# A change to a kernel

A Trainium2 kernel in raw Bass. Each change is traced through the code before it is run; then its result is given, and at the end why.

## The inputs

From the reference program:

~~~python
kernel_name = 'mk_macaron_d1_jaxref_r8_ac37a9'
_drawn_inputs = setup_inputs
def setup_inputs(seed: int=0):
    np.random.seed(seed)
    _w = jnp.asarray
    def _L0_attn_setup():
        import jax, jax.numpy as jnp
        import numpy as np
        D_MODEL = 128
        NUM_HEADS = 16
        D_K = D_MODEL // NUM_HEADS
        BATCH, SEQ = (2, 256)
        key = jax.random.key(seed)
        k = jax.random.split(key, 5)
        std = np.sqrt(2.0 / (D_MODEL + D_MODEL)).astype(np.float32)
        return {'x': jax.random.normal(k[0], (BATCH, SEQ, D_MODEL), dtype=jnp.float32), 'WQ': jax.random.normal(k[1], (D_MODEL, D_MODEL), dtype=jnp.float32) * std, 'WK': jax.random.normal(k[2], (D_MODEL, D_MODEL), dtype=jnp.float32) * std, 'WV': jax.random.normal(k[3], (D_MODEL, D_MODEL), dtype=jnp.float32) * std, 'WO': jax.random.normal(k[4], (D_MODEL, D_MODEL), dtype=jnp.float32) * std}
    _L0_attn_in = _L0_attn_setup()
    def _L0_ffn_setup():
        import jax, jax.numpy as jnp
        import numpy as np
        B, T, D, H, E, TOPK = (2, 256, 128, 256, 8, 2)
        key = jax.random.key(seed)
        ks = jax.random.split(key, 5)
        s_in = 1.0 / np.sqrt(D)
        s_hid = 1.0 / np.sqrt(H)
        return {'x': jax.random.normal(ks[0], (B, T, D), dtype=jnp.float32), 'gate_w': jax.random.normal(ks[1], (E, D), dtype=jnp.float32) * s_in, 'w1': jax.random.normal(ks[2], (E, H, D), dtype=jnp.float32) * s_in, 'w2': jax.random.normal(ks[3], (E, D, H), dtype=jnp.float32) * s_hid, 'w3': jax.random.normal(ks[4], (E, H, D), dtype=jnp.float32) * s_in}
    _L0_ffn_in = _L0_ffn_setup()
    _d = {'L0_attn_x': _L0_attn_in['x'], 'L0_attn_WQ': _L0_attn_in['WQ'], 'L0_attn_WK': _L0_attn_in['WK'], 'L0_attn_WV': _L0_attn_in['WV'], 'L0_attn_WO': _L0_attn_in['WO'], 'L0_ffn_gate_w': _L0_ffn_in['gate_w'], 'L0_ffn_w1': _L0_ffn_in['w1'], 'L0_ffn_w2': _L0_ffn_in['w2'], 'L0_ffn_w3': _L0_ffn_in['w3']}
    _x0 = _d['L0_attn_x']
    _d['L0_attn_x'] = jax.random.normal(jax.random.fold_in(jax.random.key(seed), 1), (16, 256, 128), dtype=_x0.dtype)
    del _x0
    return _d
def setup_inputs(seed=0):
    import zlib
    import numpy as np
    out = dict(_drawn_inputs(seed))
    spreads = {}
    factors = {}
    for name, (base, spread) in spreads.items():
        noise = np.random.default_rng([zlib.crc32(name.encode()), seed]).standard_normal(out[name].shape)
        drawn = base * np.exp(spread * noise) if base else spread * noise
        out[name] = jnp.asarray(drawn.astype(out[name].dtype))
    for name, factor in factors.items():
        out[name] = (out[name] * factor).astype(out[name].dtype)
    return out
~~~

## The kernel

This version passes the check below. Parts that the changes do not touch are left out, as marked.

~~~python
from contextlib import ExitStack
import numpy as np
import concourse.bass as bass
from concourse import mybir
F32 = mybir.dt.float32
F16 = mybir.dt.float16
BF16 = mybir.dt.bfloat16
I32 = mybir.dt.int32
ALU = mybir.AluOpType
ACT = mybir.ActivationFunctionType
AX = mybir.AxisListType
P = 128
D = 128
SEQ = 256
HEADS, DK = 16, 8
E, HID = 8, 256
TILES = 4
GTOK = TILES * P
# ... lines 19 to 21 left out
PAIRS = 8
HALF = 64
WSCALE = 256.0
EPS = 1e-5
NEG = -1.0e30
MLIMIT = 60000.0
SM_SCALE = DK ** -0.5
SLOTS = 256
# ... lines 30 to 33 left out
SETS, SECOND = 4, 2
# ... lines 35 to 37 left out
NT = tuple((2 * n * P + E * (SLOTS - 1)) // SLOTS for n in RT)
# ... lines 39 to 41 left out
Y_TILE = tuple(sum(NT[:s]) for s in range(SETS))
Y_SECOND = Y_TILE[SECOND]
Y_DENSE = (0, E * BLOCKS[0])
U_TILE = tuple(y + E * BLOCKS[0] for y in Y_TILE)
U_SECOND = U_TILE[SECOND]
U_DENSE = (0, E * BLOCKS[0] + sum(NT))
U_END = U_DENSE[1] + E * BLOCKS[1]
T_DENSE = (0, BLOCKS[0])
A_TILE = tuple(sum(RT[:s]) for s in range(SETS))
D_H = 2
D_HID = 4
D_Y = 2
D_IO = 4
D_YG = 4
D_XT = 6
D_YW = 2
D_S = 1
D_ST = 1
D_PT = 4
D_O = 1
def freed(n):
    return n + 1
def done(n, depth=0):
    return n + 1 + depth
def build_macaron(nc, x_in, w_up1, w_up3, w_down, w_small, out, batches):
    groups = batches * SEQ // GTOK
    assert groups == GROUPS and batches == 2 * GROUPS
    rows = [n * SLOTS for n in NT]
    sorted_x = [nc.dram_tensor(f"sorted_x{k}", (rows[k], 2 * D), F16, kind="Internal").ap() for k in range(SETS)]
    qk_rows = [nc.dram_tensor(f"qk_rows{k}", (P, 4, GTOK), F16, kind="Internal").ap() for k in range(2)]
    sorted_y = [nc.dram_tensor(f"sorted_y{k}", (rows[k], D), F32, kind="Internal").ap() for k in range(SETS)]
    ctx = ExitStack()
    with ctx:
        def sb(name, shape, dt):
            return ctx.enter_context(nc.sbuf_tensor(name, shape, dt))
        def sem(name):
            return ctx.enter_context(nc.semaphore(name))
        X = sb("X", [P, groups * TILES * D], F32)
        w1h = sb("w1h", [P, E * HID], F16)
        w1l = sb("w1l", [P, E * HID], F16)
        w3h = sb("w3h", [P, E * HID], F16)
        w3l = sb("w3l", [P, E * HID], F16)
        w2h = sb("w2h", [P, CHUNKS * D], F16)
        w2l = sb("w2l", [P, CHUNKS * D], F16)
        NSMALL = 4 * D + E
        wsh = sb("wsh", [P, NSMALL], F16)
        wsl = sb("wsl", [P, NSMALL], F16)
        wsmall_f = sb("wsmall_f", [P, NSMALL], F32)
# ... lines 90 to 97 stand in the diff
        zeros = sb("zeros", [P, 2 * D], F16)
        ones_h = sb("ones_h", [P, 2 * D], F16)
        value_row = sb("value_row", [P, 2 * D // 32, 32], F32)
        bounds = sb("bounds", [P, E, ETILES], F32)
        before = sb("before", [P, E, E], F32)
        tile_no = sb("tile_no", [P, NTMAX, E - 1], F32)
        stats = sb("stats", [P, TILES, 6], F32)
        meanvar = sb("meanvar", [P, TILES, 2], F32)
        var_eps = sb("var_eps", [P, TILES], F32)
        minus_half = sb("minus_half", [P, TILES], F32)
        rstd = sb("rstd", [P, TILES], F32)
        xn = sb("xn", [P, TILES, D], F32)
        xh = sb("xh", [P, 2, GTOK], F16)
        xl = sb("xl", [P, 2, GTOK], F16)
        r_stats = sb("r_stats", [P, GROUPS, TILES, 6], F32)
        r_meanvar = sb("r_meanvar", [P, GROUPS, TILES, 2], F32)
        r_var_eps = sb("r_var_eps", [P, GROUPS, TILES], F32)
        r_rstd = sb("r_rstd", [P, GROUPS, TILES], F32)
        r_shift = sb("r_shift", [P, GROUPS, TILES], F32)
        r_xn = sb("r_xn", [P, 2, TILES, D], F32)
        warm = sb("warm", [P, 2], F32)
        xs = sb("xs", [P, ALL, 2 * D], F16)
        xth = sb("xth", [P, 2, 2, GTOK], F16)
        logit = sb("logit", [P, ALL, E], F32)
        masked = sb("masked", [P, ALL, E], F32)
        score = sb("score", [P, ALL, E], F32)
        hot1 = sb("hot1", [P, ALL, E], F32)
        hot2 = sb("hot2", [P, ALL, E], F32)
        comb = sb("comb", [P, max(DT), E], F32)
        top = sb("top", [P, 6, ALL], F32)
        chosen = sb("chosen", [P, RTMAX + 1, E], BF16)
        over = sb("over", [P, E, ETILES], F32)
        ntiles = sb("ntiles", [P, E], F32)
        shares = sb("shares", [P, E, E], F32)
        start = sb("start", [P, E], F32)
        passed = sb("passed", [P, NTMAX, E - 1], F32)
        expert = sb("expert", [P, NTMAX], F32)
        woffset = sb("woffset", [P, SETS, NTMAX + 1], I32)
        place = sb("place", [P, RTMAX, E], F32)
        rowf = sb("rowf", [P, 2, RTMAX], F32)
        row = sb("row", [P, SETS, 2, RTMAX], I32)
        weight = sb("weight", [P, 2, 2, ALL], F32)
        yg = sb("yg", [P, D_YG, 2, D], F32)
        qksplit = sb("qksplit", [P, 2, 4, GTOK], F16)
        zc = sb("zc", [P, 2, 2, PAIRS, GTOK], F16)
# ... lines 143 to 146 left out
        negmax_t = sb("negmax_t", [P, 2, SEQ], F16)
        pt_flat = sb("pt", [P, D_PT * 3 * 512], F32)
        pt = pt_flat[:, :].rearrange("p (a b) -> p a b", a=D_PT)
        ot = sb("ot", [P, 2, HG, SEQ], F32)
        rden = sb("rden", [P, 2, HEADS], F32)
        on = sb("on", [P, 2, D], F32)
        oh = sb("oh", [P, SEQ], F16)
        ol = sb("ol", [P, SEQ], F16)
        wstage = zc[:, :, :, :, :].rearrange("p a b c d -> p (a b c d)").bitcast(F32)[:, 0:12 * 512]\
            .rearrange("p (k n) -> p k n", n=512)
        taken = [0]
        def part_of(n, shape, dt=F16):
            size = n * int(np.prod(shape)) // (1 if dt is F32 else 2)
# ... lines 160 to 162 left out
            if dt is not F32:
# ... lines 164 to 176 left out
        bank = ctx.enter_context(nc.psum_tensor("bank", [P, 8, 512], F32))
        B_H1, B_H3, B_T = 0, 2, 5
        B_Y = 4, 7
        B_S, B_ST, B_O = 0, 2, 5
# ... lines 181 to 193 left out
        consts = sem("consts")
# ... lines 195 to 222 left out
        r_rstd_done = sem("r_rstd_done")
        r_shift_made = sem("r_shift_made")
        r_scaled = sem("r_scaled")
        r_xn_first = sem("r_xn_first")
        r_xn_done = sem("r_xn_done")
        xs_hi = sem("xs_hi")
        xs_lo = sem("xs_lo")
        gate_step = sem("gate_step")
        gate_diff = sem("gate_diff")
        gate_tanh = sem("gate_tanh")
        hot_done = sem("hot_done")
        rows_done = sem("rows_done")
        tiles_done = sem("tiles_done")
        zeroed = [sem(f"zeroed{k}") for k in range(SETS)]
        scattered = [sem(f"scattered{k}") for k in range(SETS)]
        xt_loaded = [sem(f"xt_loaded{k}") for k in range(2 * D_XT)]
        y_stored = [sem(f"y_stored{k}") for k in range(D_IO)]
        gathered = [sem(f"gathered{k}") for k in range(D_YG)]
        x_sum = sem("x_sum")
        s_ready = sem("s_ready")
        s_reduced = sem("s_reduced")
        m_combined = sem("m_combined")
        clamp_done = sem("clamp_done")
        m_placed = sem("m_placed")
        st_ready = sem("st_ready")
        exp_done = sem("exp_done")
        pv_done = sem("pv_done")
        o_copied = sem("o_copied")
        m1_ready = sem("m1_ready")
        m1_freed = sem("m1_freed")
        oh_done = sem("oh_done")
        ol_done = sem("ol_done")
        rden_done = sem("rden_done")
        on_done = sem("on_done")
        x_attn = sem("x_attn")
        qk_stored = sem("qk_stored")
        zc_done = [sem("zc_done0"), sem("zc_done1")]
        vaug_set = sem("vaug_set")
        zc_set = sem("zc_set")
        out_done = sem("out_done")
        held = sem("held")
        def hold(eng, what, value):
            eng.wait_ge(what, value)
            eng.sem_inc(held, 1)
        def no_use(eng, use, count):
            if count is m1_freed:
# ... lines 269 to 275 stand in the diff
        ROUTED = FIRST
        assert batches == FIRST + 6
        def m0_route(g):
            return M0_ATT + (6 * g + 15 if g < 4 else (40, 43, 45, 48)[g - 4])
        M0_SUMS = 0, 1, M0_ATT + 37, M0_ATT + 47
        def m0_use(g, which=0):
            if g < 2 or g == 2 and which < 3:
                return M0_ATT + 4 * g + which
            if g == groups - 1:
                return M0_ATT + (36, 38, 39, 42)[which]
            return M0_ATT + 6 * g - 6 + which + (2 if which == 3 else 0)
        def y_place(s, i):
            k = Y_TILE[s] + i
            return k % D_IO, k // D_IO
        def stores(s, y):
            return (sum(NT[:s + 1]) + D_IO - 1 - y) // D_IO
        def x_place(s, i):
            k = Y_TILE[s] + i - (Y_SECOND if s >= SECOND else 0)
            ring, first = (xt_second, D_XT) if s >= SECOND else (xt_first, 0)
            return ring[:, k % D_XT], xt_loaded[first + k % D_XT], k // D_XT
        def tile_before(s, i):
            k = Y_TILE[s] + i - D_XT
            return None if k < (Y_SECOND if s >= SECOND else 0) else k + U_TILE[0]
        def block_end(k):
            p = 1 if k >= T_DENSE[1] else 0
            return U_DENSE[p] + E * (k - T_DENSE[p]) + E - 1
        EARLY = 2 * TILES
        ADD_STEPS = RT[1] // 2
        GATHERS = ([(0, t, k) for t in range(RT[0]) for k in range(2)],
                   [(s, t, k) for s in (2, 3) for t in range(RT[s]) for k in range(2)])
        def gather_unit(p, d):
            return U_TILE[3] + 2 + 9 * d // 13 if p else U_TILE[1] + 2 + 7 * d // 10
        assert gather_unit(0, 2 * EARLY - 1) + 2 * LAG < U_SECOND
        assert gather_unit(0, len(GATHERS[0]) - 1) < U_SECOND
        assert gather_unit(1, len(GATHERS[1]) - 1) + LAG < U_END
        def add_units(b):
            return [(1, 2 * b + v) for v in (0, 1)]
        def b_ok(b):
            return not isinstance(b, int) or b < batches
        def G_ok(g):
            return not isinstance(g, int) or g < groups
        AHEAD = 4
        def score_bank(b, q, u):
            k = AHEAD + u
            seq, pos = (b + 1, q + 1) if k < PAIRS else (b + 2, q + 2)
            return None if isinstance(seq, int) and seq >= batches else (seq, pos, k % PAIRS)
        def score_banks(n):
            return B_S if n % 2 == 0 else B_ST
# ... lines 324 to 329 left out
        def _(sp):
# ... lines 331 to 337 left out
            def fill(k):
                sp.dma_start(sorted_x[k].rearrange("(t p) d -> p t d", p=P),
                             zeros[:, :].unsqueeze(1).broadcast_to([P, rows[k] // P, 2 * D])).then_inc(zeroed[k], 16)
            sp.wait_ge(consts, 1)
            fill(0)
# ... lines 343 to 346 left out
            fill(1)
# ... lines 348 to 351 left out
            def blank_keys():
                sp.wait_ge(w_lo, 13)
                for par in range(2):
                    for side, what in ((0, zeros), (1, ones_h)):
                        sp.dma_start(zc[:, par, side].rearrange("p a b -> p (a b)").rearrange("p (n c) -> p n c", c=2 * D),
                                     what[:, :].unsqueeze(1).broadcast_to([P, 16, 2 * D])).then_inc(zc_set, 16)
            sp.wait_ge(consts, 18)
            blank_values()
            blank_keys()
            def load(s, i):
                x, loaded, _ = x_place(s, i)
                if tile_before(s, i) is not None:
# ... lines 364 to 370 left out
            def keep_products(g, par):
# ... lines 372 to 375 left out
                sp.dma_start(qk_rows[par], qksplit[:, par]).then_inc(qk_stored, 16)
            def stack(g, par, half):
# ... lines 378 to 380 left out
                src = qk_rows[par].rearrange("(h i) c t -> i c h t", i=2 * DK)
                pairs = slice(4 * half, 4 * half + 4)
                for r, parts in enumerate((slice(1, 3), slice(1, 4, 2), slice(0, 3, 2))):
                    for side in range(2):
                        part = (parts.start, (parts.start + (parts.step or 1)))[side]
                        sp.dma_start(zc[r:P:8, par, side, pairs, :], src[:, part, pairs, :])\
                            .then_inc(zc_done[half], 16)
            def place_max(b, q):
                hold(sp, m1_freed, (max_use(b - 1) + 1) if not isinstance(b, int) or b > 0 else 1)
                e = q % 2
                for a in range(2):
                    r = HALF * (a + 1) - 1
                    sp.dma_start(zc[r:r + 1, (q // 2) % 2, 0, :, e * SEQ:(e + 1) * SEQ],
# ... lines 394 to 416 left out
            def first_groups(k):
                if k == Y_SECOND - LAG - 1:
                    keep_products(0, 0)
                if k == Y_SECOND - LAG:
                    sp.wait_ge(consts, CONSTS)
# ... lines 422 to 431 left out
            for b in range(batches):
                step(b, b % 4, b // 2)
                if b in (2, 4):
                    fill(1 + b // 2)
# ... lines 436 to 443 left out
                sp.wait_ge(x_sum, 2 * (A_TILE[s] + t + n))
                finished(R0[s] + t, n)
            for t in range(0, 12, TILES):
                routed_finished(2, t, TILES)
            dense_finished(0)
            routed_finished(2, 12, TILES)
            routed_finished(3, 0, TILES)
            dense_finished(1)
            routed_finished(3, 4, TILES)
            routed_finished(3, 8, 2)
            dense_finished(2)
            sp.wait_ge(out_done, 16 * 10)
        @block.gpsimd
        def _(pool):
            ps = nc.gpsimd
            ps.memset(zeros[:, :], 0.0).then_inc(consts, 1)
            ps.memset(minus_half[:, :], -0.5).then_inc(consts, 1)
            ps.memset(ident[:, :], 0.0).then_inc(consts, 1)
            pool.wait_ge(consts, 3)
            ps.affine_select(out=ident[:, :], in_=ident[:, :], compare_op=ALU.not_equal, fill=1.0, base=0,
                             pattern=[[-1, P]], channel_multiplier=1).then_inc(consts, 1)
            pool.wait_ge(consts, 4)
            ps.tensor_copy(ident_h[:, :], ident[:, :]).then_inc(consts, 1)
            ps.tensor_copy(ident_b[:, :], ident[:, :]).then_inc(consts, 1)
            def routing_constants():
                ps.iota(rank[:, :, :], pattern=[[0, ALL], [-1, E]], base=E, channel_multiplier=0,
                        allow_small_or_imprecise_dtypes=True).then_inc(consts, 1)
                ps.memset(ones_b[:, :], 1.0).then_inc(consts, 1)
                ps.memset(earlier[:, :], 1.0).then_inc(consts, 1)
                ps.memset(chosen[:, RTMAX, :], 0.0).then_inc(consts, 1)
                ps.memset(before[:, :, :], 1.0).then_inc(consts, 1)
                ps.iota(bounds[:, :, :], pattern=[[0, E], [SLOTS, ETILES]], base=0, channel_multiplier=0,
                        allow_small_or_imprecise_dtypes=True).then_inc(consts, 1)
                ps.iota(tile_no[:, :, :], pattern=[[1, NTMAX], [0, E - 1]], base=0, channel_multiplier=0,
                        allow_small_or_imprecise_dtypes=True).then_inc(consts, 1)
                pool.wait_ge(consts, 13)
                ps.affine_select(out=earlier[:, :], in_=earlier[:, :], compare_op=ALU.is_ge, fill=0.0,
                                 base=-1, pattern=[[1, P]], channel_multiplier=-1).then_inc(consts, 1)
                ps.affine_select(out=before[:, :, :], in_=before[:, :, :], compare_op=ALU.is_ge, fill=0.0,
                                 base=-1, pattern=[[1, E], [-1, E]], channel_multiplier=0).then_inc(consts, 1)
                ps.memset(ones_h[:, :], 1.0).then_inc(consts, 1)
                ps.memset(value_row[:, :, :], 0.0).then_inc(consts, 1)
                pool.wait_ge(consts, 17)
                ps.memset(value_row[:, :, DK:DK + 1], 1.0).then_inc(consts, 1)
            def masks():
# ... lines 489 to 498 stand in the diff
                pool.wait_ge(eps_added, done(n))
                ps.tensor_tensor(rstd[:, :], var_eps[:, :], minus_half[:, :], ALU.pow).then_inc(rstd_done, 1)
            def route_norm(s, g, buf):
                n = GROUPS * s + g
                hold(pool, r_mean, TILES * (n + 1))
                ps.tensor_scalar(r_var_eps[:, buf, :], r_meanvar[:, buf, :, 1], EPS, None, ALU.add)\
                    .then_inc(r_eps_added, 1)
                if s == 0:
                    ps.tensor_scalar(r_shift[:, buf, :], r_meanvar[:, buf, :, 0], -1.0, None, ALU.mult)\
                        .then_inc(r_shift_made, 1)
                pool.wait_ge(r_eps_added, done(n))
                ps.tensor_tensor(r_rstd[:, buf, :], r_var_eps[:, buf, :], minus_half[:, :], ALU.pow)\
                    .then_inc(r_rstd_done, 1)
                if s == 0:
                    pool.wait_ge(r_rstd_done, done(n))
                    pool.wait_ge(r_shift_made, n + 1)
                    ps.tensor_tensor(r_shift[:, buf, :], r_shift[:, buf, :], r_rstd[:, buf, :], ALU.mult)\
                        .then_inc(r_scaled, 1)
            FREE = 12
            def batch_pace(b, u):
                pool.wait_ge(st_ready, done(PAIRS * b + u))
            def first_pace(n):
                if n >= FREE:
                    pool.wait_ge(hi_done, done((n - FREE) * 7 // 10, D_H))
                elif n >= 4 and n % 2 == 0:
                    pool.wait_ge(rg_ready, min(GROUPS, 3 + n // 2))
            def scatter(s, t, pace=None, ks=range(2)):
                if t == 0 and 0 in ks:
                    pool.wait_ge(rows_done, s + 1)
                    pool.wait_ge(xs_lo, GROUPS * (s // SECOND) + -(-(R0[s] + RT[s]) // TILES))
                    pool.wait_ge(zeroed[s], 16)
                for k in ks:
                    if pace is not None:
                        pace(2 * t + k)
                    ps.indirect_dma_start(
                        out=sorted_x[s],
                        out_offset=bass.IndirectOffsetOnAxis(ap=row[:, s, k, t:t + 1], axis=0),
                        in_=xs[:, R0[s] + t, :], in_offset=None).then_inc(scattered[s], 16)
            def gather(s, t, ks=range(2)):
                if t == 0 and 0 in ks:
                    for y in range(D_IO):
                        pool.wait_ge(y_stored[y], 16 + 16 * stores(s, y))
                a = A_TILE[s] + t
                if a >= D_YG:
                    pool.wait_ge(x_sum, 2 * (a - D_YG + 1))
                for k in ks:
                    ps.indirect_dma_start(
# ... lines 546 to 561 left out
            def clamp(b, q):
                hold(pool, m_combined, done(b))
                ps.tensor_scalar(negmax_h[:, q % 2],
                                 negmax[:, q % 2].rearrange("p h a s -> p s (h a)")[:, 0:2, :],
                                 -MLIMIT, MLIMIT, ALU.max, ALU.min).then_inc(clamp_done, 1)
            def step(b, q, G, scores=True, ln=True, gathers=(), route=None, scatters=(None, ())):
                first, moments = scatters
                for slot in range(PAIRS):
# ... lines 570 to 576 left out
                    if slot == 1 and route is not None:
# ... lines 578 to 600 left out
        def _(act):
# ... lines 602 to 611 left out
            def x_high(use, par):
                act.wait_ge(m0_ready, done(use))
                s_.activation(xh[:, par, :], bank[:, B_M0, :], ACT.Copy).then_inc(m0_hi, 1)
# ... lines 615 to 666 left out
            def ahead(n, begin, end):
# ... lines 668 to 679 left out
            def experts(s, end, beside=None):
                for i in range(NT[s]):
                    y_copy(s, i)
                    ahead(U_TILE[s] + i + LAG, 0, end)
# ... lines 684 to 687 left out
            def dense(p, end, beside=None):
                act.wait_ge(comb_done, p + 1)
                for m in range(BLOCKS[p]):
                    for e in range(E):
                        y_weigh(p, m, e)
                        ahead(U_DENSE[p] + E * m + e + LAG, 0, end)
# ... lines 694 to 713 left out
            for i in range(LAG):
                ahead(i, 0, U_SECOND)
# ... lines 716 to 719 left out
            def q_high(G, par):
                act.wait_ge(m0_ready, done(m0_use(G, 1)))
                s_.activation(qksplit[:, par, 1, :], bank[:, B_M0, :], ACT.Copy, scale=1.0 / WSCALE)\
                    .then_inc(m0_hi, 1)
            def k_high(G, par):
                act.wait_ge(m0_ready, done(m0_use(G, 2)))
                s_.activation(qksplit[:, par, 2, :], bank[:, B_M0, :], ACT.Copy, scale=1.0 / WSCALE)\
                    .then_inc(m0_hi, 1)
            def v_copy(G, par):
                act.wait_ge(m0_ready, done(m0_use(G, 3)))
                s_.activation(vaug[:, par, :, :, 0:DK],
# ... lines 731 to 736 left out
            def max_copy(b, q, use):
# ... lines 738 to 740 left out
                s_.activation(negmax_t[0:HEADS, q % 2, :], bank[0:HEADS, B_M1, :].bitcast(F16)[:, 0:SEQ],
                              ACT.Copy).then_inc(m1_freed, 1)
            def o_high(use):
                act.wait_ge(m1_ready, done(use))
                s_.activation(oh[:, :], bank[:, B_M1, 0:SEQ], ACT.Copy).then_inc(oh_done, 1)
            def step(b, q, G, prev=True, route=None):
                for u in range(PAIRS):
# ... lines 748 to 751 left out
                    s_.activation(pt[:, hg, (u % 2) * 768:(u % 2 + 1) * 768].rearrange("p (a n) -> p a n", a=2),
                                  bank[:, B_ST:B_ST + 2, 0:384], ACT.Exp, scale=SM_SCALE).then_inc(exp_done, 1)
# ... lines 754 to 764 left out
                    if u == 4:
# ... lines 766 to 769 left out
                        if route is not None:
# ... lines 771 to 777 left out
                    if u == 6 and route is not None:
# ... lines 779 to 813 left out
            for i in range(LAG):
                ahead(U_SECOND + i, U_SECOND, U_END)
# ... lines 816 to 821 left out
        def _(dve):
# ... lines 823 to 842 left out
            def x_low(n_hi, use, par):
                dve.wait_ge(m0_hi, done(n_hi))
                v_.tensor_tensor(xl[:, par, :], bank[:, B_M0, :], xh[:, par, :], ALU.subtract)\
# ... lines 846 to 886 left out
            def first(src, peak, which, hot, t0, n):
                ts = slice(t0, t0 + n)
# ... lines 889 to 895 left out
            def second(t0, n, s=None):
                ts = slice(t0, t0 + n)
                link(v_.scalar_tensor_tensor(masked[:, ts, :], hot1[:, ts, :], NEG, logit[:, ts, :],
                                             ALU.mult, ALU.add))
                first(masked, 2, 3, hot2, t0, n)
                if s is not None:
                    routed = slice(R0[s], R0[s] + RT[s])
# ... lines 903 to 927 left out
            def tile_experts(s):
                n = NT[s]
                link(v_.tensor_tensor(passed[:, 0:n, :], tile_no[:, 0:n, :],
                                      start[:, 1:E].unsqueeze(1).broadcast_to([P, n, E - 1]),
                                      ALU.is_ge))
# ... lines 933 to 935 left out
            def weights(use, p, t0, n):
                ts = slice(t0, t0 + n)
# ... lines 938 to 942 left out
            def combine(p):
                n = DT[p]
                ts, cs = slice(D0[p], D0[p] + n), slice(0, n)
# ... lines 946 to 994 left out
            def weight_low(k):
                cols = slice(k * 512, (k + 1) * 512)
# ... lines 997 to 1005 left out
            for g in range(GROUPS):
                if g >= 2:
                    logits_first(g - 2)
                if g == 5:
                    dve.wait_ge(rg_copied, 4)
                    dve.wait_ge(consts, 15)
# ... lines 1012 to 1053 left out
            def q_low(G, par):
                dve.wait_ge(m0_hi, done(3 * G + 1))
                v_.scalar_tensor_tensor(qksplit[:, par, 0, :], bank[:, B_M0, :], 1.0 / WSCALE,
                                        qksplit[:, par, 1, :], ALU.mult, ALU.subtract).then_inc(m0_freed, 1)
            def k_low(G, par):
                dve.wait_ge(m0_hi, done(3 * G + 2))
                v_.scalar_tensor_tensor(qksplit[:, par, 3, :], bank[:, B_M0, :], 1.0 / WSCALE,
                                        qksplit[:, par, 2, :], ALU.mult, ALU.subtract).then_inc(m0_freed, 1)
            def row_max(b, q, k, b0=B_S):
                dve.wait_ge(s_ready, done(PAIRS * b + k))
                v_.tensor_reduce(negmax[:, q % 2, k],
                                 bank[:, b0:b0 + 2, 0:384].rearrange("p a (s k) -> p a s k", k=P),
# ... lines 1066 to 1070 left out
            def o_norm(b, u0, qb):
                use = u0 + qb
                view = bank[:, B_M1, :].rearrange("p (h r) -> p h r", r=32)
                dve.wait_ge(m1_ready, done(use))
                v_.reciprocal(rden[:, qb, :], view[:, :, DK]).then_inc(rden_done, 1)
                dve.wait_ge(rden_done, 2 * (b - 1) + qb + 1)
                v_.tensor_tensor(on[:, qb, :].rearrange("p (h d) -> p h d", d=DK), view[:, :, 0:DK],
                                 rden[:, qb, :].unsqueeze(2).broadcast_to([P, HEADS, DK]), ALU.mult)\
                    .then_inc(m1_freed, 1)
            def o_low(b):
                dve.wait_ge(oh_done, b)
                v_.tensor_tensor(ol[:, :], bank[:, B_M1, 0:SEQ], oh[:, :], ALU.subtract).then_inc(m1_freed, 1)
# ... lines 1083 to 1086 left out
            def step(b, q, G, prev=True, adds=(), route=None, buf=None):
                odd = q % 2 == 1
                for k in range(PAIRS):
                    ahead = score_bank(b, q, k)
                    if ahead is not None:
                        row_max(*ahead)
# ... lines 1093 to 1107 left out
                    if route is not None:
# ... lines 1109 to 1240 left out
        def _(pe):
            t_ = nc.tensor
            pe.sem_inc(y_ready, D_HID)
            pe.sem_inc(pv_done, D_PT)
            def x_transpose(n, use):
# ... lines 1246 to 1248 left out
                for t in range(TILES):
                    last = t_.transpose(bank[:, B_M0, t * P:(t + 1) * P], xn[:, t, :], ident[:, :])
                last.then_inc(m0_ready, 1)
            def split_product(dst, ah, al, bh, bl):
                t_.matmul(dst, ah, bh, start=True, stop=False)
                t_.matmul(dst, ah, bl, start=False, stop=False)
                return t_.matmul(dst, al, bh, start=False, stop=True)
            def transposes(dst, g, halves=range(2)):
                for h in halves:
                    for t in range(TILES):
                        c0 = h * GTOK + t * P
                        last = t_.transpose(dst[:, c0:c0 + P],
                                            xs[:, bass.ds(TILES * g + t, 1), h * D:(h + 1) * D]
                                            .rearrange("p a b -> p (a b)"), ident_h[:, :])
                return last
            def gates(into, buf):
                gate = slice(4 * D, 4 * D + E)
                for t in range(TILES):
                    xh_, xl_ = xth[:, buf, 0, t * P:(t + 1) * P], xth[:, buf, 1, t * P:(t + 1) * P]
                    dst = into[:, t * E:(t + 1) * E]
                    t_.matmul(dst, xh_, wsh[:, gate], start=True, stop=False)
                    t_.matmul(dst, xh_, wsl[:, gate], start=False, stop=False)
                    t_.matmul(dst, xl_, wsh[:, gate], start=False, stop=False)
                    last = t_.matmul(dst, xl_, wsl[:, gate], start=False, stop=True)
                return last
# ... lines 1274 to 1283 left out
            def transpose_rows(g, halves=range(2)):
# ... lines 1285 to 1289 left out
                last = transposes(bank[:, B_M0, :].bitcast(F16), g, halves)
                if 1 in halves:
                    last.then_inc(m0_ready, 1)
# ... lines 1293 to 1295 left out
            def sums(s):
# ... lines 1297 to 1300 left out
                dst = bank[:, B_M0, 0:(n + 1) * E]
                t_.matmul(dst, earlier[:, :], chosen[:, RTMAX - n:, :], start=True, stop=False,
                          skip_group_check=True)
                for t in range(n):
                    last = t_.matmul(dst[:, (t + 1) * E:], ones_b[:, :],
                                     chosen[:, RTMAX - n + t, :].unsqueeze(1).broadcast_to([P, n - t, E]),
                                     start=False, stop=t == n - 1, skip_group_check=True)
                last.then_inc(m0_ready, 1)
            def block_parts(p, m):
                if T_DENSE[p] + m > 0:
                    pe.wait_ge(t_copied, T_DENSE[p] + m)
                for h in range(2):
                    for u in range(2):
                        c0 = h * SLOTS + u * P
                        last = t_.transpose(t_bank[:, c0:c0 + P],
                                            xs[:, bass.ds(D0[p] + 2 * m + u, 1), h * D:(h + 1) * D]
                                            .rearrange("p a b -> p (a b)"), ident_h[:, :])
                last.then_inc(t_ready, 1)
# ... lines 1319 to 1321 left out
            def weight_columns(s, count=None):
# ... lines 1323 to 1326 left out
                base = Y_TILE[s] - (Y_SECOND if s >= SECOND else 0)
                regs = [column_regs[(base + i) % COLUMNS] for i in range(i0, i1)]
# ... lines 1329 to 1331 left out
            def dense_up(p, m, e, between=None):
                n, par = U_DENSE[p] + E * m + e, (T_DENSE[p] + m) % 2
# ... lines 1334 to 1336 left out
                for ready, read, b0, wh, wl in ((h1_ready, silu_done, B_H1, w1h, w1l),
                                                (h3_ready, prod_done, B_H3, w3h, w3l)):
                    pe.wait_ge(read, freed(n))
                    for c in range(2):
                        cols = slice(e * HID + c * P, e * HID + (c + 1) * P)
                        last = split_product(bank[:, b0 + n % 2, c * SLOTS:(c + 1) * SLOTS],
                                             wh[:, cols], wl[:, cols], xd[:, par, 0], xd[:, par, 1])
                    last.then_inc(ready, 1)
                    if between is not None and ready is h1_ready:
                        between()
            def tile_up(s, i, between=None):
# ... lines 1348 to 1350 left out
                for ready, read, b0, wh, wl in ((h1_ready, silu_done, B_H1, w1h, w1l),
                                                (h3_ready, prod_done, B_H3, w3h, w3l)):
                    pe.wait_ge(read, freed(n))
                    for c in range(2):
                        cols = bass.ds(columns[s][i] + c * P, P)
                        last = split_product(bank[:, b0 + n % 2, c * SLOTS:(c + 1) * SLOTS],
                                             wh[:, cols], wl[:, cols], x[:, 0], x[:, 1])
                    last.then_inc(ready, 1)
                    if between is not None and ready is h1_ready:
                        between()
            def down(n, offset):
                q = n % D_HID
                toks = [[slice(c * SLOTS + u * P, c * SLOTS + (u + 1) * P) for c in range(2)] for u in range(2)]
                dst = [y_half(n)[:, u * D:(u + 1) * D] for u in range(2)]
                pe.wait_ge(hi_done, done(n, D_H))
                for u in range(2):
                    for c in range(2):
                        cols = bass.ds(offset + c * D, D)
                        t_.matmul(dst[u], hidh[:, q, toks[u][c]], w2h[:, cols], start=u + c == 0, stop=False,
                                  skip_group_check=True)
                        t_.matmul(dst[u], hidh[:, q, toks[u][c]], w2l[:, cols], start=False, stop=False,
                                  skip_group_check=True)
                pe.wait_ge(lo_done, done(n, D_H))
                for u in range(2):
                    for c in range(2):
                        cols = bass.ds(offset + c * D, D)
                        last = t_.matmul(dst[u], hidl[:, q, toks[u][c]], w2h[:, cols], start=False, stop=c == 1,
                                         skip_group_check=True)
                last.then_inc(y_ready, 1)
# ... lines 1380 to 1416 left out
                            tile_up(0, later)
                        if beside:
                            beside(E * m + e)
            pe.wait_ge(consts, 6)
            pe.wait_ge(w_lo, 1)
            transpose_first(0)
            for g in range(1, GROUPS):
                if g == 5:
                    pe.wait_ge(consts, 15)
                    sums(0)
                transpose_first(g)
                gate_first(g - 1)
            gate_first(GROUPS - 1)
            block_parts(0, 0)
            pe.wait_ge(rg_copied, GROUPS)
            for i in range(LAG):
                dense_up(0, 0, i)
            def first_columns(n):
                if n == 5:
                    sums(1)
                if n >= 6:
                    weight_columns(0, PIECE)
            dense(0, first_columns)
            WQ, WK, WV, WO = (slice(k * D, (k + 1) * D) for k in range(4))
            def project(G, par, which):
                use = m0_use(G, 1 + which)
                pe.wait_ge(m0_freed, use)
                if which < 2:
                    w = (WQ, WK)[which]
                    last = split_product(bank[:, B_M0, :], wsh[:, w], wsl[:, w], xh[:, par, :], xl[:, par, :])
                else:
                    for t in range(TILES):
                        toks = slice(t * P, (t + 1) * P)
                        last = split_product(bank[:, B_M0, toks], xh[:, par, toks], xl[:, par, toks],
                                             wsh[:, WV], wsl[:, WV])
                last.then_inc(m0_ready, 1)
            def side(a):
                return slice(HALF * a, HALF * (a + 1))
            def score_products(b, q, u, G_z=None, b0=B_S, spare=0):
                par, e = (q // 2) % 2, q % 2
                if G_z is not None and u % 4 == 0:
                    pe.wait_ge(zc_done[u // 4], 96 * (G_z + 1))
                if not spare or PAIRS * b + u > spare:
                    pe.wait_ge(s_reduced, freed(PAIRS * b + u) - spare)
                for qb in range(2):
# ... lines 1462 to 1476 stand in the diff
                if u == 0:
                    pe.wait_ge(m_placed, 32 * (b + 1))
                pe.wait_ge(exp_done, freed(PAIRS * b + u))
# ... lines 1480 to 1491 stand in the diff
                pe.wait_ge(clamp_done, done(b))
                if not isinstance(use, int) or use > 0:
                    pe.wait_ge(m1_freed, use)
                dst = bank[0:HEADS, B_M1, :].bitcast(F16)
                for qb in range(2):
                    last = t_.transpose(dst[:, qb * P:(qb + 1) * P], negmax_h[:, q % 2, qb, :], ident_h[:, :])
                last.then_inc(m1_ready, 1)
            def values(b, q, hg):
                v = 4 * b + hg
                par, e = (q // 2) % 2, q % 2
                pe.wait_ge(exp_done, done(2 * v + 1, D_ST))
                if hg % 2 == 0:
                    pe.wait_ge(o_copied, freed(2 * b + hg // 2))
                c0 = (hg % 2) * SEQ
                buf = pt[:, hg]
                for j in range(4):
                    t_.matmul(bank[32 * j:32 * j + 32, B_O, c0:c0 + SEQ], vaug[:, par, 2 * e, 4 * hg + j, :],
                              buf[:, 384 * j:384 * j + SEQ], start=True, stop=False, skip_group_check=True)
                for j in range(4):
                    last = t_.matmul(bank[32 * j:32 * j + 32, B_O, c0 + P:c0 + SEQ],
                                     vaug[:, par, 2 * e + 1, 4 * hg + j, :],
                                     buf[:, 384 * j + SEQ:384 * (j + 1)], start=False, stop=True,
                                     skip_group_check=True)
                last.then_inc(pv_done, 1)
            def o_back(b, q, u0, qb):
                use = u0 + qb
                pe.wait_ge(o_copied, done(2 * (b - 1) + 1, D_O))
                pe.wait_ge(m1_freed, use)
                for hg in range(HG):
                    last = t_.transpose(bank[:, B_M1, hg * P:(hg + 1) * P],
                                        ot[:, (q - 1) % 2, hg, qb * P:(qb + 1) * P], ident[:, :])
                last.then_inc(m1_ready, 1)
            def o_transpose(use):
                pe.wait_ge(m1_freed, use)
                for qb in range(2):
                    last = t_.transpose(bank[:, B_M1, qb * P:(qb + 1) * P], on[:, qb, :], ident[:, :])
                last.then_inc(m1_ready, 1)
            def o_project(use):
                pe.wait_ge(m1_freed, use)
                for qb in range(2):
                    toks = slice(qb * P, (qb + 1) * P)
                    last = split_product(bank[:, B_M1, toks], oh[:, toks], ol[:, toks], wsh[:, WO], wsl[:, WO])
                last.then_inc(m1_ready, 1)
            def step(b, q, G, prev=True, route=None):
                par = (q // 2 + 1) % 2
                for u in range(PAIRS):
# ... lines 1538 to 1546 stand in the diff
                    if q % 2 == 1 and u in (1, 3) and G_ok(G + 2):
                        project(G + 2, (q // 2) % 2, u // 2)
                    if b == ROUTED and u == 7:
                        sums(2)
                    if q % 2 == 0 and u == 3 and G_ok(G + 1):
                        project(G + 1, par, 2)
                    if u in (1, 3) and prev:
                        o_back(b, q, m1_use(b), u // 2)
                    if u == 4:
                        if b_ok(b + 1):
                            max_transpose(b + 1, q + 1, max_use(b))
                        else:
                            pe.wait_ge(m1_freed, max_use(b))
                            no_use(pe, max_use(b), m1_ready)
                    if u == 5 and prev:
                        o_transpose(m1_use(b) + 3)
                    if q % 2 == 0 and u == 5 and G_ok(G + 2):
                        x_transpose(G + 2, m0_use(G + 2))
                    if u in (5, 6) and route is not None:
                        transpose_rows(route, [u - 5])
                    if u in (2, 4, 6):
                        values(b, q, u // 2 - 1)
                    if u == 7:
                        if route is not None:
                            gate(route)
                        if prev:
                            o_project(m1_use(b) + 4)
                        else:
                            for use in (max_use(b) + 1, max_use(b) + 2):
                                pe.wait_ge(m1_freed, use)
                                no_use(pe, use, m1_ready)
                    if b == ROUTED + 2:
                        weight_columns(2, PIECE)
            def second_columns(slot):
                if slot >= NT[0] - 8:
                    weight_columns(1, PIECE)
            def first_groups(slot):
                first = NT[1] - 6
                if slot == first:
                    x_transpose(0, m0_use(0))
                if first < slot <= first + 3:
                    project(0, 0, slot - first - 1)
                if slot == first + 4:
                    x_transpose(1, m0_use(1))
                if first + 4 < slot <= first + 6:
                    project(1, 1, slot - first - 5)
            experts(0, second_columns)
            experts(1, first_groups)
            for k in range(PAIRS):
                score_products(0, 0, k, 0, score_banks(k), 1)
                score_masks(score_banks(k))
            for k in range(AHEAD):
                score_products(1, 1, k, None, score_banks(k), 1)
                score_masks(score_banks(k))
# ... lines 1601 to 1628 left out
def kernel(L0_attn_x, L0_attn_WQ, L0_attn_WK, L0_attn_WV, L0_attn_WO, L0_ffn_gate_w, L0_ffn_w1,
# ... lines 1630 to 1634 left out
    assert (seq, d) == (SEQ, D)
# ... lines 1636 to 1643 left out
    out = nc.dram_tensor("out", (batches * SEQ, D), F32, kind="ExternalOutput").ap()
    build_macaron(nc, *args, out, batches)
    r = run_bass_kernel_spmd(nc, [arrays], core_ids=[0])
    return r.results[0]["out"].reshape(batches, SEQ, D)
~~~

## The check

Each version is built for the chip and then run in the instruction-level simulator with its race detector on. The run must end, and the outputs must be finite and agree with the reference within bounds. A version can fail by a data race, a semaphore race, a deadlock, NaN or inf, wrong values, a read of memory that it has not written, or a refusal by the build. The simulator fills memory that was never written with NaN and refuses most reads of bytes that still belong to an earlier tile.

## Change 1, to the kernel above

~~~diff
--- before.py
+++ after.py
@@ -90,8 +90,8 @@
         ident = sb("ident", [P, P], F32)
         ident_h = sb("ident_h", [P, P], F16)
         ident_b = sb("ident_b", [P, P], BF16)
-        causal = sb("causal", [P, 4, P], BF16)
-        causal_t = sb("causal_t", [P, 4, P], BF16)
+        causal = sb("causal", [P, 2, P], BF16)
+        causal_t = sb("causal_t", [P, 2, P], BF16)
         rank = sb("rank", [P, ALL, E], F32)
         earlier = sb("earlier", [P, P], BF16)
         ones_b = sb("ones_b", [P, P], BF16)
@@ -269,7 +269,7 @@
                 eng.wait_ge(m1_freed, use)
                 eng.wait_ge(m1_ready, use + 1)
             eng.sem_inc(count, 1)
-        CONSTS = 22
+        CONSTS = 24
         block = ctx.enter_context(nc.Block())
         M0_ATT = 2
         FIRST = 10
@@ -489,10 +489,12 @@
                 ps.memset(causal[:, :, :], 0.0).then_inc(consts, 1)
                 ps.memset(causal_t[:, :, :], 0.0).then_inc(consts, 1)
                 pool.wait_ge(consts, 20)
-                ps.affine_select(out=causal[:, :, :], in_=causal[:, :, :], compare_op=ALU.is_ge, fill=NEG,
-                                 base=0, pattern=[[0, 4], [-1, P]], channel_multiplier=1).then_inc(consts, 1)
-                ps.affine_select(out=causal_t[:, :, :], in_=causal_t[:, :, :], compare_op=ALU.is_ge, fill=NEG,
-                                 base=0, pattern=[[0, 4], [1, P]], channel_multiplier=-1).then_inc(consts, 1)
+                for a in range(2):
+                    rows = slice(HALF * a, HALF * (a + 1))
+                    ps.affine_select(out=causal[rows], in_=causal[rows], compare_op=ALU.is_ge, fill=NEG,
+                                     base=0, pattern=[[0, 2], [-1, P]], channel_multiplier=1).then_inc(consts, 1)
+                    ps.affine_select(out=causal_t[rows], in_=causal_t[rows], compare_op=ALU.is_ge, fill=NEG,
+                                     base=-HALF, pattern=[[0, 2], [1, P]], channel_multiplier=-1).then_inc(consts, 1)
             def layer_norm(n):
                 hold(pool, ln_mean, TILES * (n + 1))
                 ps.tensor_scalar(var_eps[:, :], meanvar[:, :, 1], EPS, None, ALU.add).then_inc(eps_added, 1)
@@ -1462,15 +1464,21 @@
                     q0 = e * SEQ + qb * P
                     for a in range(2):
                         rows = slice(HALF * a, HALF * (a + 1) - 1)
-                        t_.matmul(bank[:, b0 + a, qb * P:(qb + 1) * P + qb * P],
-                                  zc[rows, par, 0, u, q0:q0 + P], zc[rows, par, 1, u, e * SEQ:q0 + P],
-                                  start=qb == 0, stop=False, skip_group_check=True)
+                        for g in range(2):
+                            t_.matmul(bank[side(g), b0 + a, qb * P:(qb + 1) * P + qb * P],
+                                      zc[rows, par, 0, u, q0 + HALF * g:q0 + HALF * (g + 1)],
+                                      zc[rows, par, 1, u, e * SEQ:q0 + P],
+                                      start=qb == 0, stop=False, skip_group_check=True)
             def causal_ends(dst):
-                return dst[:, 0:384].rearrange("p (s k) -> p s k", k=P)[:, 0:3:2, :]
+                return dst.rearrange("p (s k) -> p s k", k=P)[:, 0:3:2, :]
+            def one(a):
+                return ident_b[side(a), side(a)]
             def score_masks(b0=B_S):
                 for a in range(2):
-                    last = t_.matmul(causal_ends(bank[:, b0 + a, :]), ident_b[:, :], causal[:, 0:2, :],
-                                     start=False, stop=True, skip_group_check=True)
+                    t_.matmul(causal_ends(bank[side(0), b0 + a, 0:384]), one(a), causal[side(a), :, :],
+                              start=False, stop=True, skip_group_check=True)
+                    last = t_.matmul(causal_ends(bank[side(1), b0 + a, 0:384])[:, :, HALF:P], one(a),
+                                     causal[side(a), :, 0:HALF], start=False, stop=True, skip_group_check=True)
                 last.then_inc(s_ready, 1)
             def score_t_products(b, q, u):
                 par, e = (q // 2) % 2, q % 2
@@ -1480,12 +1488,16 @@
                 for kb in range(2):
                     k0 = e * SEQ + kb * P
                     for a in range(2):
-                        t_.matmul(bank[:, B_ST + a, kb * SEQ:SEQ + kb * P], zc[side(a), par, 1, u, k0:k0 + P],
-                                  zc[side(a), par, 0, u, k0:(e + 1) * SEQ],
-                                  start=kb == 0, stop=False, skip_group_check=True)
+                        for g in range(2):
+                            t_.matmul(bank[side(g), B_ST + a, kb * SEQ:SEQ + kb * P],
+                                      zc[side(a), par, 1, u, k0 + HALF * g:k0 + HALF * (g + 1)],
+                                      zc[side(a), par, 0, u, k0:(e + 1) * SEQ],
+                                      start=kb == 0, stop=False, skip_group_check=True)
             def score_t_masks():
                 for a in range(2):
-                    last = t_.matmul(causal_ends(bank[:, B_ST + a, :]), ident_b[:, :], causal_t[:, 0:2, :],
+                    t_.matmul(causal_ends(bank[side(0), B_ST + a, 0:384])[:, :, 0:HALF], one(a),
+                              causal_t[side(a), :, HALF:P], start=False, stop=True, skip_group_check=True)
+                    last = t_.matmul(causal_ends(bank[side(1), B_ST + a, 0:384]), one(a), causal_t[side(a), :, :],
                                      start=False, stop=True, skip_group_check=True)
                 last.then_inc(st_ready, 1)
             def max_transpose(b, q, use):
@@ -1538,9 +1550,8 @@
                     ahead = score_bank(b, q, u)
                     if ahead is not None:
                         score_products(*ahead, G + 1 if ahead[1] % 2 == 0 else None)
+                        score_masks()
                     score_t_products(b, q, u)
-                    if ahead is not None:
-                        score_masks()
                     score_t_masks()
                     if u == 0 and prev:
                         values(b - 1, q - 1, 3)
~~~

### Trace

1. The diff, in order.
 - `causal` and `causal_t` shrink from `[P, 4, P]` to `[P, 2, P]` BF16.
 - `CONSTS` goes from 22 to 24.
 - `masks()` builds each mask in two 64-partition halves, four `affine_select`s instead of two, each incrementing `consts`. `causal_t` gets base `-HALF`.
 - `score_products` splits each matmul into output halves `side(g)`, in banks `b0 + a`.
 - `causal_ends` takes a ready slice. `one(a)` is a 64x64 block of `ident_b`. `score_masks` issues four K=64 matmuls instead of two K=128 ones.
 - `score_t_products` and `score_t_masks` get the same treatment in banks `B_ST + a`.
 - In PE `step`, `score_masks()` moves ahead of `score_t_products`.

2. Count of `consts`. Three memsets give 3, the ident select 4, two copies 6. `routing_constants` adds iota, ones_b, earlier, chosen, before, bounds and tile_no: 13. Two selects give 15, ones_h and value_row 17, the value_row column 18. The two mask memsets give 20, matching `pool.wait_ge(consts, 20)`. Four selects give 24 = `CONSTS`. The waits for 15, 18 and 20 lie before the new increments and keep their meaning. A wait for 24 needs every increment, so no subset can satisfy it.

3. Who guards PE's first read of the masks? SP executes `sp.wait_ge(consts, CONSTS)` at `k == Y_SECOND - LAG` in `first_groups`. The lines after it are left out, but `keep_products(0, 0)` comes one slot earlier and the `stack` copies that raise `zc_done` need those stored rows. PE waits for `zc_done[u // 4] >= 96 * (G_z + 1)` in the first `score_products`. Each half gets 3 x 2 DMAs x 16 = 96, so the chain reaches all 24 increments. Whether `stack` sits after the wait is in the omitted lines; the raised constant preserves that arrangement.

4. Pool writes. Each select reads and writes its own 64 partitions in place after both memsets are waited for. The halves are disjoint, so four consecutive selects share no bytes. Pattern `[[0, 2], [±1, P]]` has 256 elements, equal to 2 x 128 of the new shape. `rows` is local to `masks()`, so the outer list `rows` used by `fill` is not touched.

5. Mask values, with p' counted within each half from the operand's first partition. `causal` keeps p' - k >= 0: row 0 keeps k=0 only, row 63 keeps k=0..63, and k=64..127 is NEG for every row. `causal_t` keeps k - 64 - p' >= 0: row 0 keeps k=64..127, row 63 keeps k=127 only. Would a channel index based on absolute partitions break half a=1? Yes, its masks would be shifted by 64. The Trainium skill does not say which applies. The code passes the same base for both halves, which is right only for a relative index; the usual operand-relative meaning is consistent with it. This remains a small doubt.

6. Score masks. Output `side(0)` holds queries 0..63 of a block. Columns 0:128 and 256:384 are the diagonal blocks of qb=0 and qb=1 (qb=1 writes 128:384). Full `causal[side(a), :, :]` masks keys above p', all keys 64..127 included. Output `side(1)` holds queries 64..127: keys 0..63 are all allowed and left alone, and columns 64..127 of each block receive `causal[..., 0:HALF]`, masked where k' > p'. Query 64 keeps key 64, query 127 keeps all. Shapes are [64,2,128] and [64,2,64] on both sides.

7. Transposed masks. Keys 0..63, queries 0..63 get `causal_t[..., HALF:P]`, kept where j' >= p'; queries 64..127 are all allowed. Keys 64..127 get the full row: queries 0..63 all NEG, queries 64..127 kept where j-64 >= p'. kb=0 writes 0:256 and kb=1 writes 256:384, so segments 0 and 2 are again diagonal. Correct.

8. Does a `start=True` from g=1 erase the bits of g=0? The Trainium skill's PSUM page says `first_mm` clears the bank only on the 32-partition quadrants written. g=0 covers quadrants 0 and 1, g=1 covers 2 and 3. For qb=0 each clears its own pair and writes columns 0:128. For qb=1, columns 128:384 find clear bits and overwrite. The masks find set bits and add. The last trip kb=1 behaves alike with 256:384, and no start falls between a product and its mask.

9. Product operands. For u=0, e=0, qb=1, g=1, a=1: stationary `zc[64:127, par, 0, 0, 192:256]`, moving columns 0:256, output partitions 64:128, columns 128:384. K=63, M=64, N=256; 384 fp32 is 1536 bytes, inside a bank. g=0 uses columns 128:192. The two stationaries together cover the old 128. Transposed: `k0 + 64g` does the same with all 64 rows. Starts 0 and 64 are legal tile positions, and `ident_b[64:128, 64:128]` is a true identity, in BF16 like the masks.

10. Can narrower tiles collide in PSUM? Row half a=0 writes only bank `b0`, and a=1 only `b0 + 1`, in products and masks alike, so different row tiles never share a bank. Column tiles g=0 and g=1 share a bank on disjoint partitions, which the PSUM page permits. `score_banks` gives 0 or 2, so parity a keeps its bank parity in the opening too. `values` and the M0/M1 uses go to other banks.

11. Is one increment on the last mask enough now that it covers only a=1, g=1? The Trainium skill's tensor-engine page states that matmuls start and complete in program order, tiles included, and that a single increment on the last is sound. `s_ready` and `st_ready` therefore cover all four masks and the eight products.

12. The reorder. `score_products` and the moved `score_masks()` both use banks 0 and 1 by default. The mask call has no wait, so `s_ready` comes no later than before. `score_t_products` still waits for `m_placed` and `exp_done` freed(8b+u). Publishing scores before those waits removes a dependency rather than adding one; DVE's `row_max` may simply start sooner. Its reads are of banks 0 and 1 while PE fills 2 and 3. The next write to banks 0 and 1 still waits for `s_reduced`. At the last sequences `ahead` is None and both calls are skipped together, so counts of `s_ready` match.

13. Weighing. No count, range or order fails. The riskiest new access is the pair of row tiles writing scores and masks concurrently; it is closed by bank index `b0 + a` matching row half `side(a)`, with the increment on the last matmul. The residual doubts are the channel index base in step 5 and unseen `stack` placement. The forecast is a pass.

Verdict before the run: it passes the check (chance of passing: 87 in 100).

### Result

The version failed with a data race.

~~~text
RaceCondition: Serialization hazard (Pool instruction with Q7 core 4 reading SBUF partitions 64-79 then Pool instruction with Q7 core 0 reading SBUF partitions 64-79): the earlier instruction completes at semaphore $170 >= 512 and engine Pool has only waited for $170 >= 0 when the current instruction issues; two Q7 cores both reading, or both writing, the same 16 SBUF partitions at the same time can corrupt data and hang the Pool engine (seen on trn2 hardware). Make the Pool engine wait for the earlier instruction's completion before it issues the current one.
Earlier instruction:
I-1011 :  PL DMACopy out=[dt.float16@sorted_x1_set:[[256, 5888], [1, 256]]] in=[dt.float16@xs_set+7936:[[8192, 128], [1, 256]], dt.int32@row_set+63:[[128, 128], [1, 1]], R[Pool_last_index_1009]] queue=qPoolDynamic mode=Copy oob_is_err=True cce_op=AluOpType.bypass single_packet=False ant_dge_precooked=False  update:S[scattered1]+=16
Current instruction:
I-1021 :  PL TensorScalarAffineSelect out=[dt.bfloat16@causal_set+16384:[[256, 64], [1, 256]]] in=[R[Pool_val_-246811958_1022], dt.bfloat16@causal_set+16384:[[256, 64], [1, 256]]] base=0 pattern=[[0, 2], [-1, 128]] channel_multiplier=1 compare_op=AluOpType.is_ge fill_value=nan  update:S[consts]++1
~~~

## Trying a fix

The message sets I-1011, the scatter of set 1 whose offsets are `row_set+63` (s=1, k=1, t=15: increment 32, thus 512 on `scattered1`), against I-1021, the select of `causal[rows]` for a=1 (16384 = 64 * 256). Pool waited only for 0 there. The scatter's 128-partition operand puts core 4 on partitions 64-79. A Pool compute operand starting at 64 counts cores from its start, so core 0 reads 64-79 as well. The change's half-partition `rows` starts this; the a=1 select of `causal_t` has the same slip. Every Pool operand must start at partition 0. A wait on `scattered1` would leave later full-width Pool work exposed to the shifted cores. Full selects give the upper halves; partitions 0-63 are then cleared and selected again, with waits between.

~~~diff
--- before.py
+++ after.py
@@ -270,5 +270,5 @@
                 eng.wait_ge(m1_ready, use + 1)
             eng.sem_inc(count, 1)
-        CONSTS = 24
+        CONSTS = 26
         block = ctx.enter_context(nc.Block())
         M0_ATT = 2
@@ -490,10 +490,16 @@
                 ps.memset(causal_t[:, :, :], 0.0).then_inc(consts, 1)
                 pool.wait_ge(consts, 20)
-                for a in range(2):
-                    rows = slice(HALF * a, HALF * (a + 1))
-                    ps.affine_select(out=causal[rows], in_=causal[rows], compare_op=ALU.is_ge, fill=NEG,
-                                     base=0, pattern=[[0, 2], [-1, P]], channel_multiplier=1).then_inc(consts, 1)
-                    ps.affine_select(out=causal_t[rows], in_=causal_t[rows], compare_op=ALU.is_ge, fill=NEG,
-                                     base=-HALF, pattern=[[0, 2], [1, P]], channel_multiplier=-1).then_inc(consts, 1)
+                ps.affine_select(out=causal[:, :, :], in_=causal[:, :, :], compare_op=ALU.is_ge, fill=NEG,
+                                 base=-HALF, pattern=[[0, 2], [-1, P]], channel_multiplier=1).then_inc(consts, 1)
+                ps.affine_select(out=causal_t[:, :, :], in_=causal_t[:, :, :], compare_op=ALU.is_ge, fill=NEG,
+                                 base=0, pattern=[[0, 2], [1, P]], channel_multiplier=-1).then_inc(consts, 1)
+                pool.wait_ge(consts, 22)
+                ps.memset(causal[0:HALF, :, :], 0.0).then_inc(consts, 1)
+                ps.memset(causal_t[0:HALF, :, :], 0.0).then_inc(consts, 1)
+                pool.wait_ge(consts, 24)
+                ps.affine_select(out=causal[0:HALF, :, :], in_=causal[0:HALF, :, :], compare_op=ALU.is_ge, fill=NEG,
+                                 base=0, pattern=[[0, 2], [-1, P]], channel_multiplier=1).then_inc(consts, 1)
+                ps.affine_select(out=causal_t[0:HALF, :, :], in_=causal_t[0:HALF, :, :], compare_op=ALU.is_ge, fill=NEG,
+                                 base=-HALF, pattern=[[0, 2], [1, P]], channel_multiplier=-1).then_inc(consts, 1)
             def layer_norm(n):
                 hold(pool, ln_mean, TILES * (n + 1))
~~~

Every mask operand now starts at partition 0, so core k stays on partitions 16k to 16k+15, as in the scatter. Rows 64-127 keep p - 64 - k >= 0 and k - p >= 0, the wanted masks; rows 0-63 are rebuilt after waits for 22 and 24. Six increments after 20 make `CONSTS` 26. The main risk is a second fault in the PE tiles that the Pool error hid, or a left-out line holding a literal count; a pass is likely. Chance of passing: 84 in 100.

The patched version passed the check.

The run confirms that selects starting at partition 0 satisfy the check; it was not run on a chip. The patch cures the fault: each core keeps its own partitions, and the PE part of the change stays. It costs two memsets and two waits. "Every Pool operand must start at partition 0" is too strong: a shifted operand is safe where waits order the cores. The objection to waiting on `scattered1` rests on unprinted call order and was not run.

## Why change 1 failed

A Pool compute instruction counts its Q7 cores from its operand's start partition, and issue order alone does not hold one core back until another has finished an earlier instruction. The rule, which the message states, concerns partitions and not bytes. Before the change both selects covered all 128 partitions from 0, so each core met only its own 16. The hazard is real on trn2: a chip could see corruption or a hang.

The trace in hindsight. Step 4 stopped short: "The halves are disjoint, so four consecutive selects share no bytes." That is true of the bytes, but it does not settle Pool ordering. It never asked which Q7 core serves partition 64 when the operand starts there, nor which Pool instruction might still be running.

The printed `scatter` increments `scattered[s]` with no wait on it in that function, and the waits in `masks()` are on `consts` alone. The printed `layer_norm` follows its own `hold` on `ln_mean`, not the selects' increments. A full-width instruction after the a=1 select could therefore be a second pair (not run). Where `masks()` is called is not printed, but the shifted start at 64 was.

Step 5 named a channel-index doubt. In the patched version every select starts at partition 0, where a relative and an absolute index agree, so no run settles it. Step 13 is where the trace is false: "No count, range or order fails" does not hold, because the order of Pool instructions fails. It ranked PE row tiles as the riskiest access and left out the Pool cores altogether.

To carry over. When a change makes a Pool compute instruction start at a partition other than 0, map its Q7 cores from that start and find every other Pool instruction, before or after it and DMAs issued there included, in which a different core reads the same 16 partitions that it reads, or writes the same 16 that it writes. Check that Pool waits for the earlier of the two to complete before it issues the later one.
